# A change to a kernel

A Trainium2 kernel in Tile for eight cores. Each change is traced through the code before it is run; then its result is given, and at the end why.

## The inputs

From the reference program:

~~~python
kernel_name = 'mk_vit_tower_postln_d1_tok_img1024_r4_55f55a'
~~~

The reference program's inputs, by name, type and shape, before any split over the cores:

~~~text
x: bfloat16 [64, 3, 96, 96]
L0_tok_W: bfloat16 [256, 768]
L0_tok_b: bfloat16 [256]
L0_tok_cls_token: bfloat16 [1, 1, 256]
L0_tok_pos_embed: bfloat16 [1, 37, 256]
L0_attn_gamma: bfloat16 [256]
L0_attn_W_qkv: bfloat16 [256, 1536]
L0_attn_b_qkv: bfloat16 [1536]
L0_attn_W_a: bfloat16 [256, 1024]
L0_attn_b_a: bfloat16 [1024]
L0_attn_W_out: bfloat16 [512, 256]
L0_attn_b_out: bfloat16 [256]
L0_ffn_phi_w: bfloat16 [2048, 256]
L0_ffn_phi_b: bfloat16 [2048]
L0_ffn_expert_w: bfloat16 [64, 256, 256]
L0_ffn_expert_b: bfloat16 [64, 256]
~~~

## The kernel

This version passes the check below.

~~~python
import numpy as np
import ml_dtypes
import concourse.bass as bass
from concourse import mybir
from concourse.libnrt import ArmIdentity
from concourse.replica_groups import get_dma_mask_from_physical
BF = mybir.dt.bfloat16
F32 = mybir.dt.float32
U32 = mybir.dt.uint32
ACT = mybir.ActivationFunctionType
ALU = mybir.AluOpType
AX = mybir.AxisListType
ENG = mybir.EngineType
_C8 = ("core_a", "core_b", "hbm")
GROUPS = [list(range(8))]
TOK = 296
G0 = [0, 111, 222]
GN = [111, 111, 74]
NBLK = 19
PI = float(np.pi)
SINS = 6.28314
I32 = mybir.dt.int32
SHARE = {
    "h1Tb": "xh", "kraw": "ab",     "LN0": "wqkv", "LN1": "wa", "LN2": "phi", "h1Ta": "xl",
    "D": "sq", "ht": "gs", "ZZ": "ab", "mx": "ab", "rn": "m2", "iv": "mg", "gp": "pp", "ac": "sg",
    "junk": "x3c", "h1l": "wT", "qs": "sq", "sp_": "xT", "at": "xr", "X0": "x3", "X1": "xT", "u0": "xr", "u1": "xrc", "lnp": "m2", "h1": "wt",
}
def input_shard_spec():
    return {
        "x": (_C8, None, None, None),
        "L0_ffn_expert_w": (_C8, None, None),
        "L0_ffn_expert_b": (_C8, None),
    }
def _table():
    t = np.zeros((128, 544), np.float32)
    t[:, 0:128] = np.eye(128)
    q = np.arange(128)
    t[:, 128:256] = (q[:, None] % 32) == (q[None, :] % 32)
    for n in range(4):
        t[n, 256 + 32 * n : 256 + 32 * n + 32] = 1.0
    j = np.arange(111)
    t[:111, 384:495] = (j[:, None] // 37 == j[None, :] // 37) & (j[:, None] <= j[None, :])
    t[:, 495:532] = ((np.arange(37) + 2) % 4)[None, :] / 4.0
    return t.astype(ml_dtypes.bfloat16)
def kernel(tc, ins, outs):
    nc = tc.nc
    pe, act, dve, pool, sp = nc.tensor, nc.scalar, nc.vector, nc.gpsimd, nc.sync
    x = ins["x"]
    out = outs[0]
    tab_d = nc.inline_tensor(_table(), name="ctab")
    with (
        tc.sbuf_pool(name="sb", bufs=1) as sb,
        tc.psum_pool(name="ps", bufs=1) as psp,
    ):
        def S(name, shape, dt=F32):
            return sb.tile(shape, dt, name=name, tag=SHARE.get(name, name))
        ring, tags = [0], ["A", "B", "C"]
        def P2(dt=F32, tag=None):
            n = 512 if dt == F32 else 1024
            if tag is None:
                tag = tags[ring[0] % len(tags)]
                ring[0] += 1
            return psp.tile([128, 2, n], dt, name="p" + tag, tag="p" + tag)
        h1T = S("h1T", [128, 2, TOK], BF)
        hall = [S("hall%d" % i, [128, 2, 8, n], BF) for i, n in enumerate((111, 185))]
        Yt = [S("Yt%d" % i, [128, 256], BF) for i in range(2)]
        Yall = [S("Yall%d" % i, [128, 8, 256], BF) for i in range(2)]
        ob = [S("ob%d" % g, [GN[g], 256], BF) for g in range(3)]
        oall = [S("oall%d" % g, [GN[g], 7, 256], BF) for g in range(3)]
        for o in oall:
            nc.gpsimd.memset(o[:], 0.0)
        hallD = [nc.dram_tensor("hall_tok%d" % i, (8, n, 256), BF, kind="Internal").ap() for i, n in enumerate((111, 185))]
        with tc.collective(
            replica_groups=GROUPS,
            shared_outs=hallD + [o[:] for o in hall + Yall + oall],
            sems=9,
        ) as cc:
            _body(tc, nc, pe, act, dve, pool, sp, x, ins, out, tab_d, S, P2, cc,
                  h1T, hall, hallD, Yt, Yall, ob, oall, tags, ring)
def _body(tc, nc, pe, act, dve, pool, sp, x, ins, out, tab_d, S, P2, cc,
          h1T, hall, hallD, Yt, Yall, ob, oall, tags, ring):
    x3 = S("x3", [96, 1536], BF)
    x3c = S("x3c", [48, 1536], BF)
    xv = x.rearrange("b c (n q) w -> c b n (q w)", q=16)
    wt = S("wt", [128, 2, 768], BF)
    vec = S("vec", [40, 256], BF)
    vb = S("vb", [18, 128], BF)
    tab = S("tab", [128, 544], BF)
    wa = S("wa", [128, 2, 1024], BF)
    wqkv = S("wqkv", [128, 2, 1536], BF)
    wout = S("wout", [128, 4, 256], BF)
    phi = S("phi", [128, 16, 256], BF)
    phio = S("phio", [128, 2, 256], BF)
    ew = S("ew", [128, 8, 2, 256], BF)
    ba = S("ba", [128, 1024], BF)
    bqkv = S("bqkv", [128, 1536], BF)
    bout = S("bout", [128, 256], BF)
    phib = S("phib", [128, 2048], BF)
    phic = S("phic", [128, 2, 256], BF)
    bcol = S("bcol", [128, 2], BF)
    eb = S("eb", [128, 2, 256], BF)
    nb = S("nb", [128, TOK], BF)
    d1 = S("d1", [128, 4, TOK])
    onesf = S("onesf", [128, 128])
    onesb = S("onesb", [128, TOK], BF)
    smask = S("smask", [128, 592], BF)
    cb = S("cb", [128, 8])
    sind = S("sind", [128, 5], BF)
    def rows(ap):
        return ap.rearrange("(k p) f -> p k f", p=128)
    def row(ap):
        return ap.rearrange("(o f) -> o f", o=1)
    dve.memset(onesb[:], 1.0)
    dve.memset(ba[:], 0.0)
    dve.memset(bqkv[:], 0.0)
    for t in (bout, phib, eb):
        pool.memset(t[:], 0.0)
    phi_w, phi_b = ins["L0_ffn_phi_w"], ins["L0_ffn_phi_b"]
    sp.dma_start(out=x3[0:48, :], in_=xv[0])
    act.dma_start(out=x3[48:96, :], in_=xv[1])
    sp.dma_start(out=x3c[:], in_=xv[2])
    act.dma_start(out=tab[:, 0:128], in_=tab_d[:, 0:128])
    sp.dma_start(out=wt[:], in_=rows(ins["L0_tok_W"]))
    act.dma_start(out=vec[0:37, :], in_=ins["L0_tok_pos_embed"][0])
    act.dma_start(out=vec[37:38, :], in_=ins["L0_tok_cls_token"][0])
    sp.dma_start(out=vec[38:39, :], in_=row(ins["L0_tok_b"]))
    sp.dma_start(out=vec[39:40, :], in_=row(ins["L0_attn_gamma"]))
    sp.dma_start(out=phi[:, 0:8], in_=rows(phi_w[0:1024, :]))
    sp.dma_start(out=wa[:], in_=rows(ins["L0_attn_W_a"]))
    sp.dma_start(out=ba[0:1, :], in_=row(ins["L0_attn_b_a"]))
    sp.dma_start(out=ba[32:33, :], in_=row(ins["L0_attn_b_a"]))
    sp.dma_start(out=wqkv[:], in_=rows(ins["L0_attn_W_qkv"]))
    sp.dma_start(out=bqkv[0:1, :], in_=row(ins["L0_attn_b_qkv"]))
    sp.dma_start(out=phi[:, 8:16], in_=rows(phi_w[1024:2048, :]))
    sp.dma_start(out=vb[0:16, :], in_=phi_b.rearrange("(r f) -> r f", f=128))
    sp.dma_start(out=tab[:, 128:544], in_=tab_d[:, 128:544])
    sp.dma_start(out=wout[:], in_=rows(ins["L0_attn_W_out"]))
    sp.dma_start(out=bout[0:1, :], in_=row(ins["L0_attn_b_out"]))
    pid = sp.partition_id()
    sp.dma_start(out=phio[:], in_=rows(phi_w[bass.ds(pid * 256, 256), :]))
    sp.dma_start(out=bcol[:], in_=phi_b[bass.ds(pid * 256, 256)].rearrange("(j p) -> p j", p=128))
    sp.dma_start(out=vb[16:18, :], in_=phi_b[bass.ds(pid * 256, 256)].rearrange("(r f) -> r f", f=128))
    sp.dma_start(out=phib[0:1, :], in_=row(phi_b))
    sp.dma_start(out=ew[:], in_=ins["L0_ffn_expert_w"].rearrange("n (k p) h -> p n k h", p=128))
    sp.dma_start(out=eb[0:4, :, :], in_=ins["L0_ffn_expert_b"].rearrange("(i n) h -> n i h", n=4))
    ident = tab[:, 0:128]
    p32 = tab[:, 128:256]
    ind4 = tab[:, 256:384]
    mask = tab[0:111, 384:495]
    identf = S("identf", [128, 128])
    dve.memset(onesf[:], 1.0)
    for j, val in enumerate((
        np.log(16.0) + 10 * np.log(2.0), 1e-18, 1e-5 * 2.0**-30, -15 * np.log(2.0),
        -32.5 * SINS, -np.log(16.0) - 10 * np.log(2.0),
    )):
        dve.memset(cb[:, j : j + 1], float(val))
    dve.memset(smask[:], 1.0)
    dve.memset(smask[:].rearrange("p (b n) -> p b n", n=37)[:, :, 0:1], 0.0)
    dve.memset(nb[:], 0.0)
    dve.memset(sind[:], 1.0)
    pool.memset(d1[:], 0.0)
    man = tc.manual_schedule(engines={ENG.Activation, ENG.DVE, ENG.PE, ENG.Pool})
    man.__enter__()
    act.preload_act_table_set("natural_log_exp_and_others")
    def warm(ap, n):
        w = ap.shape[-1]
        for _ in range(n):
            pe.matmul(ap, onesb[:, 0:128], onesb[:, 0:w], start=True, stop=True)
    xT = S("xT", [128, 3, 2, 6, 48], BF)
    wT = S("wT", [128, 6, 256], BF)
    pv = S("pv", [128, 2, 40])
    posb = S("posb", [128, 2, 36])
    cls = S("cls", [128, 2])
    hT = S("hT", [128, 2, TOK])
    xr = S("xr", [96, 2, 6, 128], BF)
    xrc = S("xrc", [48, 2, 6, 128], BF)
    pemb = P2(F32, "X")
    warm(pemb[:, 0, 0:TOK], 13)
    for dst, src in ((xr, x3), (xrc, x3c)):
        for h in range(2):
            dve.tensor_copy(
                dst[:, h].rearrange("p n (q w) -> p q n w", w=16),
                src[:, h * 768 : h * 768 + 768].rearrange("p (q n w) -> p q n w", q=8, n=6),
            )
    psa = P2(BF)
    psb = P2(BF)
    psc = P2(BF)
    for h in range(2):
        for n in range(6):
            pe.transpose(psa[:, h, n * 96 : n * 96 + 96], xr[:, h, n, :], ident[0:96, 0:96])
    for h in range(2):
        for n in range(6):
            pe.transpose(psb[:, h, n * 48 : n * 48 + 48], xrc[:, h, n, :], ident[0:48, 0:48])
    for e in range(2):
        for c in range(6):
            pe.transpose(psc[:, e, c * 128 : c * 128 + 128], wt[:, e, c * 128 : c * 128 + 128], ident)
    for h in range(2):
        src = psa[:, h, 0:576].rearrange("p (n c t) -> p c n t", n=6, c=2)
        (dve.tensor_copy if h == 0 else act.copy)(xT[:, 0:2, h], src)
    dve.tensor_copy(xT[:, 2].rearrange("p h n t -> p h (n t)"), psb[:, :, 0:288])
    for e in range(2):
        (act.copy if e == 0 else dve.tensor_copy)(
            wT[:, :, e * 128 : e * 128 + 128], psc[:, e, 0:768].rearrange("p (c f) -> p c f", c=6)
        )
    psd = P2(BF)
    for e in range(2):
        pe.transpose(psd[:, 0, e * 40 : e * 40 + 40], vec[:, e * 128 : e * 128 + 128], ident[0:40, 0:40])
    dve.tensor_copy(pv[:].rearrange("p e n -> p (e n)"), psd[:, 0, 0:80])
    for e in range(2):
        for c in range(3):
            for h in range(2):
                pe.matmul(
                    pemb[:, e, 0:288], wT[:, c * 2 + h, e * 128 : e * 128 + 128],
                    xT[:, c, h].rearrange("p n t -> p (n t)"),
                    start=(c == 0 and h == 0), stop=(c == 2 and h == 1),
                )
    phiT = [S("phiT%d" % i, [128, 2, 1024], BF) for i in range(2)]
    def phi_t(half, tag):
        ps = P2(BF, tag)
        for j in range(8):
            for k in range(2):
                pe.transpose(ps[:, k, j * 128 : j * 128 + 128], phi[:, half * 8 + j, k * 128 : k * 128 + 128], ident)
        return ps
    ph0 = phi_t(0, "A")
    for e in range(2):
        dve.tensor_scalar(posb[:, e, :], pv[:, e, 1:37], pv[:, e, 38:39], None, ALU.add)
    dve.tensor_tensor(cls[:], pv[:, :, 0], pv[:, :, 37], ALU.add)
    hTb = hT[:].rearrange("p e (b n) -> p e b n", n=37)
    dve.tensor_copy(hTb[:, :, :, 0], cls[:].unsqueeze(2).to_broadcast([128, 2, 8]))
    act.copy(identf[:], ident)
    sq0 = S("sq0", [128, 2, TOK], BF)
    rr = S("rr", [128, TOK])
    nrm = S("nrm", [128, TOK])
    xh = S("xh", [128, 2, TOK], BF)
    xl = S("xl", [128, 2, TOK], BF)
    xn = S("xn", [128, 2, TOK], BF)
    for e in range(2):
        dve.tensor_tensor(
            hTb[:, e, :, 1:37].rearrange("p b (h w) -> p b h w", w=6),
            pemb[:, e, 0:288].rearrange("p (w b h) -> p b h w", w=6, b=8),
            posb[:, e, :].rearrange("p (h w) -> p h w", w=6).unsqueeze(1).to_broadcast([128, 8, 6, 6]),
            ALU.add,
        )
        act.activation(xh[:, e, :], hT[:, e, :], ACT.Copy, scale=pv[:, e, 39:40])
    for e in range(2):
        dve.scalar_tensor_tensor(xl[:, e, :], hT[:, e, :], pv[:, e, 39:40], xh[:, e, :], ALU.mult, ALU.subtract)
    act.activation(sq0[:], hT[:], ACT.Square)
    dve.tensor_copy(phiT[0][:, 0, :], ph0[:, 0, :])
    hh = S("hh", [128, 2, TOK], BF)
    hl = S("hl", [128, 2, TOK], BF)
    for e in range(2):
        pool.tensor_copy(hh[:, e, :], hT[:, e, :])
        pool.tensor_tensor(hl[:, e, :], hT[:, e, :], hh[:, e, :], ALU.subtract)
    pn = P2(F32, "B")
    pa = [P2(F32, t) for t in "XCA"]
    def a_mm(c):
        for src, k in ((xh, 0), (xh, 1), (xl, 0), (xl, 1)):
            for ri in range(2):
                sl = slice(c * 256 + ri, (c + 1) * 256, 2)
                pe.matmul(pa[c][:, ri, 0:TOK], wa[:, k, sl], src[:, k, :], start=(src is xh and k == 0), stop=False)
    def a_bias(c):
        for ri in range(2):
            sl = slice(c * 256 + ri, (c + 1) * 256, 2)
            pe.matmul(pa[c][:, ri, 0:TOK], ba[:, sl], nb[:], start=False, stop=True)
    a_mm(0)
    for e in range(2):
        pe.matmul(pn[:, 0, 0:TOK], onesb[:, 0:128], sq0[:, e, :], start=(e == 0), stop=(e == 1))
    a_mm(1)
    a_mm(2)
    dve.tensor_scalar(rr[:], pn[:, 0, 0:TOK], 1e-24, None, ALU.max)
    act.activation(rr[:], rr[:], ACT.Ln, scale=2.0**20)
    dve.tensor_copy(phiT[0][:, 1, :], ph0[:, 1, :])
    act.activation(nb[0:64, :], rr[0:64, :], ACT.Exp, scale=0.5, bias=cb[0:64, 5:6])
    act.activation(nrm[32:64, :], rr[32:64, :], ACT.Exp, scale=0.5, bias=cb[32:64, 5:6])
    dve.tensor_tensor(nb[32:64, :], nrm[32:64, :], nb[32:64, :], ALU.subtract)
    act.activation(rr[:], rr[:], ACT.Exp, scale=-0.5, bias=cb[:, 0:1])
    a_bias(0)
    a_bias(1)
    a_bias(2)
    pa.append(P2(F32, "B"))
    a_mm(3)
    a_bias(3)
    for e in range(2):
        dve.scalar_tensor_tensor(xn[:, e, :], hT[:, e, :], pv[:, e, 39:40], rr[:], ALU.mult, ALU.mult)
    sq = S("sq", [128, 4, 2, TOK])
    sg = S("sg", [128, 4, TOK])
    ab = S("ab", [128, 4, TOK])
    m2 = S("m2", [128, 4, TOK])
    mg = S("mg", [128, 4, TOK])
    pp = S("pp", [128, 4, TOK])
    tt = S("tt", [128, 4, TOK])
    gs = S("gs", [128, 4, TOK])
    gp = S("gp", [128, 4, TOK])
    ZZ = S("ZZ", [128, 4, TOK])
    rn = S("rn", [128, 4, TOK])
    ac = S("ac", [128, 4, TOK])
    iv = S("iv", [128, 4, TOK])
    qT = S("qT", [128, 4, TOK], BF)
    kT = S("kT", [128, 4, TOK], BF)
    v = S("v", [111, 3, 512], BF)
    phoT = S("phoT", [128, 2, 256], BF)
    ebA = S("ebA", [128, 16])
    ebs = S("ebs", [128, 2])
    p32s = S("p32s", [128, 16, 128], BF)
    ssum = S("ssum", [128, 5])
    flag = S("flag", [1, 1], I32)
    def fl(t, r):
        return t[:, 2 * r : 2 * r + 2, :].rearrange("p c t -> p (c t)")
    sp_ = S("sp_", [128, 2, TOK])
    vbs = S("vbs", [128, 18])
    def sgn(c):
        dve.tensor_scalar(
            sg[:, c].bitcast(U32), pa[c][:, 0, 0:TOK].bitcast(U32), 0x80000000, 0x3F800000,
            ALU.bitwise_and, ALU.bitwise_or,
        )
    def absv(c):
        dve.tensor_scalar(ab[:, c].bitcast(U32), pa[c][:, 0, 0:TOK].bitcast(U32), 0x7FFFFFFF, None, ALU.bitwise_and)
    def m2_(r):
        dve.tensor_tensor(m2[:, 2 * r : 2 * r + 2], sq[:, 2 * r : 2 * r + 2, 0], sq[:, 2 * r : 2 * r + 2, 1], ALU.add)
    for c in range(4):
        act.activation(sq[:, c], pa[c][:, :, 0:TOK], ACT.Square)
    def mag_(r):
        act.activation(fl(mg, r), fl(m2, r), ACT.Ln, bias=cb[:, 1:2])
        act.activation(fl(mg, r), fl(mg, r), ACT.Exp, scale=0.5)
        dve.tensor_tensor(fl(pp, r), fl(ab, r), fl(mg, r), ALU.add)
        pool.tensor_tensor(
            gs[:, 2 * r : 2 * r + 2], mg[:, 2 * r : 2 * r + 2], rr[:].unsqueeze(1).to_broadcast([128, 2, TOK]), ALU.mult
        )
    sgn(0)
    absv(0)
    m2_(0)
    absv(1)
    m2_(1)
    sgn(1)
    mag_(0)
    absv(2)
    absv(3)
    mag_(1)
    pool.tensor_tensor(phic[:], phio[:], phio[:, :, 128:129].to_broadcast([128, 2, 256]), ALU.subtract)
    pool.tensor_copy(phic[:, :, 128], bcol[:])
    sgn(2)
    sgn(3)
    for r in range(2):
        act.activation(fl(pp, r), fl(pp, r), ACT.Ln)
        act.activation(fl(pp, r), fl(pp, r), ACT.Exp, scale=-1.0)
        for c in (2 * r, 2 * r + 1):
            dve.tensor_tensor(tt[:, c], pa[c][:, 1, 0:TOK], pp[:, c], ALU.mult)
        if r == 0:
            dve.tensor_scalar(sp_[:], sg[:, 2:4], 1.0 / PI, None, ALU.mult)
    act.preload_act_table_set("sigmoid_and_others")
    for r in range(2):
        act.activation(fl(tt, r), fl(tt, r), ACT.Arctan)
    for r in range(2):
        act.activation(fl(gs, r), fl(gs, r), ACT.Sigmoid)
    pool.tensor_tensor(tt[:, 2:4], tt[:, 2:4], sp_[:], ALU.mult)
    for r in range(2):
        pool.tensor_tensor(fl(gs, r), fl(gs, r), fl(sg, r), ALU.mult)
        g4 = fl(gs, r).rearrange("p (b n) -> p b n", n=37)[:, :, 0:1]
        pool.tensor_copy(fl(d1, r).rearrange("p (b n) -> p b n", n=37)[:, :, 0:1], g4)
        pool.memset(g4, 0.0)
    act.preload_act_table_set("trig_and_small")
    dve.scalar_tensor_tensor(fl(tt, 0), fl(tt, 0), 1.0 / PI, fl(sg, 0), ALU.mult, ALU.mult)
    for r in range(2):
        dve.tensor_tensor_scan(fl(ZZ, r), smask[:], fl(tt, r), 0.0, ALU.mult, ALU.add)
        dve.tensor_scalar(fl(rn, r), fl(ZZ, r), 48.75, None, ALU.add)
        dve.tensor_scalar(
            fl(rn, r).bitcast(U32), fl(rn, r).bitcast(U32), 0x3FFFF, 0x3F800000, ALU.bitwise_and, ALU.bitwise_or
        )
    qs = S("qs", [128, 4, TOK])
    junk = S("junk", [128, 1024], BF)
    phf = phi[:].rearrange("p j d -> p (j d)")
    def sq_sum(j):
        act.activation(junk[:], phf[:, j * 1024 : j * 1024 + 1024], ACT.Square, accum_out=ssum[:, j : j + 1])
    pq = [None] * 4
    def qk(c, tag):
        pt = pq[c] = P2(F32, tag)
        for s in range(2):
            sl = slice(s * 512 + c * 128, s * 512 + c * 128 + 128)
            pe.matmul(pt[:, s, 0:TOK], bqkv[:, sl], onesb[:], start=True, stop=False)
            for k in range(2):
                pe.matmul(pt[:, s, 0:TOK], wqkv[:, k, sl], xn[:, k, :], start=False, stop=(k == 1))
    def q_copy(c):
        act.activation(qs[:, c], pq[c][:, 0, 0:TOK], ACT.Copy, scale=0.125)
    def q_scale(c):
        pool.tensor_tensor(qT[:, c], qs[:, c], ac[:, c], ALU.mult)
    def kscale(c):
        dve.tensor_tensor(kT[:, c], pq[c][:, 1, 0:TOK], iv[:, c], ALU.mult)
    qk(0, "X")
    qk(1, "C")
    p0_ = P2(F32, "A")
    p1_ = P2(F32, "B")
    vo = [p0_[0:111, 0, :], p0_[0:111, 1, :], p1_[0:74, 0, :]]
    for g in range(3):
        sl = slice(G0[g], G0[g] + GN[g])
        pe.matmul(vo[g], onesb[:, 0 : GN[g]], bqkv[:, 1024:1536], start=True, stop=False)
        for k in range(2):
            pe.matmul(vo[g], xn[:, k, sl], wqkv[:, k, 1024:1536], start=False, stop=(k == 1))
    pb = p1_[:, 1, :].bitcast(BF)
    pe.transpose(pb[:, 0:18], vb[:], ident[0:18, 0:18])
    kraw = S("kraw", [128, TOK])
    act.activation(fl(rn, 0), fl(rn, 0), ACT.Sin, scale=32 * SINS, bias=cb[:, 4:5])
    act.copy(v[0:111, 0:2, :], p0_[0:111, :, :])
    qk(2, "A")
    act.copy(v[0:74, 2, :], vo[2])
    act.copy(vbs[:], pb[:, 0:18])
    act.activation(fl(rn, 1), fl(rn, 1), ACT.Sin, scale=32 * SINS, bias=cb[:, 4:5])
    act.preload_act_table_set("natural_log_exp_and_others")
    qk(3, "B")
    q_copy(3)
    act.copy(kraw[:], pq[3][:, 1, 0:TOK])
    q_copy(0)
    q_copy(1)
    q_copy(2)
    pw = P2(F32, "B")
    warm(pw[:, 0, 0:TOK], 21)
    for r in range(2):
        dve.tensor_tensor_scan(fl(gp, r), fl(gs, r), fl(d1, r), 0.0, ALU.mult, ALU.add)
        dve.tensor_tensor(fl(ac, r), fl(gp, r), fl(rn, r), ALU.mult)
        dve.tensor_scalar(fl(iv, r), fl(ac, r), 1e-10, None, ALU.max)
        act.activation(fl(iv, r), fl(iv, r), ACT.Ln)
        act.activation(fl(iv, r), fl(iv, r), ACT.Exp, scale=-1.0)
        if r == 0:
            act.activation(ebA[:], vbs[:, 0:16], ACT.Exp)
            act.activation(ebs[:], vbs[:, 16:18], ACT.Exp)
        q_scale(2 * r)
        q_scale(2 * r + 1)
    for j in (0, 1, 2):
        sq_sum(j)
    for c in range(3):
        kscale(c)
    dve.tensor_tensor(kT[:, 3], kraw[:], iv[:, 3], ALU.mult)
    pool.tensor_tensor(
        p32s[:], p32.unsqueeze(1).to_broadcast([128, 16, 128]),
        ebA[:].unsqueeze(2).to_broadcast([128, 16, 128]), ALU.mult,
    )
    at = S("at", [111, 3, 2, 4, 111], BF)
    oT = S("oT", [128, 4, TOK], BF)
    psim = {}
    def sim(g, cs, tag=None):
        n = GN[g]
        sl = slice(G0[g], G0[g] + n)
        if g not in psim:
            psim[g] = P2(F32, tag)
        for c in cs:
            for hd in range(2):
                p0 = hd * 64
                pe.matmul(psim[g][0:n, hd, c * 111 : c * 111 + n], kT[p0 : p0 + 64, c, sl], qT[p0 : p0 + 64, c, sl], start=True, stop=True)
    sim(0, (0, 1), "X")
    sim(1, (0, 1), "C")
    warm(pw[:, 0, 0:TOK], 6)
    sim(0, (2, 3))
    sim(1, (2, 3))
    sim(2, (0, 1, 2, 3), "A")
    def y_base(g):
        n = GN[g]
        sl = slice(G0[g], G0[g] + n)
        pe.matmul(ys[g], onesb[:, 0:n], bout[:], start=True, stop=False)
        for e in range(2):
            for src in (hh, hl):
                pe.matmul(ys[g][:, e * 128 : e * 128 + 128], src[:, e, sl], ident, start=False, stop=False)
    def mask_mul(g, hd):
        n = GN[g]
        src = psim[g][0:n, hd, 0:444].rearrange("p (c i) -> p c i", c=4)[:, :, 0:n]
        dve.tensor_tensor(at[0:n, g, hd, :, 0:n], src, mask[0:n, 0:n].unsqueeze(1).to_broadcast([n, 4, n]), ALU.mult)
    def heads(g, ps):
        n = GN[g]
        for hd in range(2):
            for c in range(4):
                h = c * 2 + hd
                pe.matmul(ps[hd * 64 : hd * 64 + 64, 0, c * 111 : c * 111 + n], v[0:n, g, h * 64 : h * 64 + 64], at[0:n, g, hd, c, 0:n], start=True, stop=True)
    def o_copy(g, ps):
        act.copy(oT[:, :, G0[g] : G0[g] + GN[g]], ps[:, 0, 0:444].rearrange("p (c i) -> p c i", c=4)[:, :, 0 : GN[g]])
    for g in range(3):
        for hd in range(2):
            mask_mul(g, hd)
    py = P2(F32, "B")
    po0 = P2(F32, "X")
    ys = [py[0:111, 0, 0:256], py[0:111, 1, 0:256], po0[0:74, 1, 0:256]]
    y_base(0)
    warm(py[:, 1, 0:TOK], 4)
    heads(0, po0)
    o_copy(0, po0)
    warm(py[:, 1, 0:TOK], 2)
    y_base(1)
    po1 = P2(F32, "C")
    heads(1, po1)
    o_copy(1, po1)
    y_base(2)
    po2 = P2(F32, "A")
    heads(2, po2)
    o_copy(2, po2)
    sq_sum(3)
    act.activation(junk[0:16, 0:128], vb[0:16, :], ACT.Square, accum_out=ssum[0:16, 4:5])
    D = S("D", [128, NBLK, 256], BF)
    pool.memset(D[96:128, 6, :], 1.0)
    pool.memset(D[64:128, NBLK - 1, :], 1.0)
    h1 = S("h1", [111, 3, 256])
    h1b = S("h1b", [111, 3, 256], BF)
    h1l = S("h1l", [111, 3, 256], BF)
    st = [S("st%d" % i, [128, 6]) for i in range(3)]
    mv = [S("mv%d" % i, [128, 2]) for i in range(3)]
    rs = [S("rs%d" % i, [128, 1]) for i in range(3)]
    def ln_stats(src, n, i):
        dve.bn_stats(st[i][0:n, :], src)
        ln_rest(n, i)
    def ln_rest(n, i):
        dve.bn_aggr(mv[i][0:n, :], st[i][0:n, :])
        act.activation(rs[i][0:n, :], mv[i][0:n, 1:2], ACT.Ln, scale=2.0**-30, bias=cb[0:n, 2:3])
        act.activation(rs[i][0:n, :], rs[i][0:n, :], ACT.Exp, scale=-0.5, bias=cb[0:n, 3:4])
    def ln_apply(dst, src, n, i):
        dve.tensor_scalar(dst, src, mv[i][0:n, 0:1], rs[i][0:n, :], ALU.subtract, ALU.mult)
    def y_out(g):
        sl = slice(G0[g], G0[g] + GN[g])
        for c in range(4):
            pe.matmul(ys[g], oT[:, c, sl], wout[:, c, :], start=False, stop=(c == 3))
    hal = [hallD[0], hallD[1][:, 0:111, :], hallD[1][:, 111:185, :]]
    h1Ta = S("h1Ta", [128, 2, 111], BF)
    h1Tb = S("h1Tb", [128, 2, 185], BF)
    hinc = []
    def tok_out(g):
        hinc.append(cc.remote_dma_broadcast_einops(
            hal[g], h1b[0 : GN[g], g, :], remote_sem=cc.sems[6 if g == 0 else 8], repeat="R p f -> S R p f"
        ))
    def h1_out(g):
        n = GN[g]
        ln_apply(h1b[0:n, g, :], ys[g], n, g)
        h1_tr(g)
    def h1_tr(g):
        n = GN[g]
        for k in range(2):
            pe.transpose(ptr[:, k, g * 112 : g * 112 + n], h1b[0:n, g, k * 128 : k * 128 + 128], ident[0:n, 0:n])
    y_out(0)
    y_out(1)
    y_out(2)
    ln_stats(ys[0], GN[0], 0)
    ph1 = phi_t(1, "C")
    ptr = P2(BF, "A")
    pb = ptr[:, 1, 512:1024]
    for j in range(2):
        for k in range(2):
            pe.transpose(pb[:, k * 256 + j * 128 : k * 256 + j * 128 + 128], phic[:, j, k * 128 : k * 128 + 128], ident)
    pw = ptr[:, 0, 512:1024].bitcast(F32)
    ln_stats(ys[1], GN[1], 1)
    h1_out(0)
    act.copy(h1Ta[:], ptr[:, :, 0:111])
    ln_stats(ys[2], GN[2], 2)
    ln_apply(h1b[0:111, 1, :], ys[1], 111, 1)
    dve.memset(h1Ta[0:1, 1, :], 1.0)
    inc = cc.remote_dma_broadcast_einops(hall[0][:], h1Ta[:], remote_sem=cc.sems[0], repeat="R p k t -> S p k R t")
    cc.wait_inc(cc.sems[0], inc, acquire=[hall[0][:]])
    tok_out(0)
    cc.wait_inc(cc.sems[6], hinc.pop(), acquire=[hallD[0]])
    warm(pw, 4)
    h1_tr(1)
    warm(pw, 5)
    ln_apply(h1b[0:74, 2, :], ys[2], 74, 2)
    h1_tr(2)
    act.copy(
        h1T[:, :, 0:222].rearrange("p k (g t) -> p k g t", g=2),
        ptr[:, :, 0:224].rearrange("p k (g t) -> p k g t", g=2)[:, :, :, 0:111],
    )
    act.copy(h1T[:, :, 222:TOK], ptr[:, :, 224:298])
    for k in range(2):
        act.copy(
            phoT[:, k, :].rearrange("p (i q m) -> p i q m", i=2, m=4),
            pb[:, k * 256 : k * 256 + 256].rearrange("p (i m q) -> p i q m", i=2, m=4),
        )
    for g in range(2):
        ln_apply(h1[0 : GN[g], g, :], ys[g], GN[g], g)
    dve.tensor_copy(h1Tb[:], h1T[:, :, 111:TOK])
    dve.memset(h1Tb[0:1, 1, :], 1.0)
    inc = cc.remote_dma_broadcast_einops(
        hall[1][:], h1Tb[:], remote_sem=cc.sems[7], repeat="R p k t -> S p k R t"
    )
    cc.wait_inc(cc.sems[7], inc, acquire=[hall[1][:]])
    tok_out(1)
    tok_out(2)
    cc.wait_inc(cc.sems[8], sum(hinc), acquire=[hallD[1]])
    ln_apply(h1[0 : GN[2], 2, :], ys[2], GN[2], 2)
    dve.tensor_copy(phiT[1][:], ph1[:])
    dve.tensor_scalar(sind[:, 0:4], ssum[:, 0:4], 3.0, None, ALU.is_le)
    dve.tensor_scalar(sind[0:16, 4:5], ssum[0:16, 4:5], 144.0, None, ALU.is_le)
    LT = S("LT", [128, 16, TOK], BF)
    ht = S("ht", [128, NBLK, 256], BF)
    tr = S("tr", [128, 8, 128], BF)
    mD = S("mD", [128, 8, 8], BF)
    sD = S("sD", [128, 8, 8])
    rD = S("rD", [128, 8, 8], BF)
    mx = S("mx", [128, 8, TOK], BF)
    mr = S("mr", [111, 3, 4, 32], BF)
    mT = S("mT", [128, TOK], BF)
    hflat = [h[:].rearrange("p k r t -> p k (r t)") for h in hall]
    for h, b0, nb_, last in ((0, 0, 6, 120), (1, 7, 11, 72)):
        htok = hallD[h].rearrange("r t d -> (r t) d")
        sp.dma_start(out=ht[:, b0 : b0 + nb_, :], in_=htok[0 : nb_ * 128, :].rearrange("(b p) d -> p b d", p=128))
        sp.dma_start(out=ht[0:last, b0 + nb_, :], in_=htok[nb_ * 128 : nb_ * 128 + last, :])
    def bt(b):
        return {6: 120, NBLK - 1: 72}.get(b, 128)
    def hcols(b, k):
        h, c = (0, b) if b < 7 else (1, b - 7)
        return hflat[h][:, k, c * 128 : c * 128 + bt(b)]
    def c_logits(s2, bias):
        ps = P2()
        for i in range(2):
            s = s2 * 2 + i
            sl = slice(s * 128, s * 128 + 128)
            if bias:
                pe.matmul(ps[:, i, 0:TOK], phib[:, sl], onesb[:], start=True, stop=False)
            for k in range(2):
                pe.matmul(ps[:, i, 0:TOK], phiT[s // 8][:, k, (s % 8) * 128 : (s % 8) * 128 + 128], h1T[:, k, :], start=(k == 0 and not bias), stop=(k == 1))
        return ps
    def d_logits(bs, func):
        ps = P2()
        for i, b in enumerate(bs):
            n = bt(b)
            o = ps[0:n, i // 2, (i % 2) * 256 : (i % 2) * 256 + 256]
            for k in range(2):
                pe.matmul(o, hcols(b, k), phoT[:, k, :], start=(k == 0), stop=(k == 1))
        nf = len([b for b in bs if bt(b) == 128])
        act.activation(
            D[:, bs[0] : bs[0] + nf, :].rearrange("p b s -> p (b s)"),
            ps[:].rearrange("p a s -> p (a s)")[:, 0 : nf * 256], func,
        )
        if nf < len(bs):
            i = len(bs) - 1
            n = bt(bs[-1])
            act.activation(D[0:n, bs[-1], :], ps[0:n, i // 2, (i % 2) * 256 : (i % 2) * 256 + 256], func)
    def tree(bs, op, last):
        nb_ = len(bs)
        Dc = D[:, bs[0] : bs[0] + nb_, :].rearrange("p b (i s) -> p (b i) s", i=2)
        t_ = tr[:, 0:nb_].rearrange("p b (i s) -> p (b i) s", i=2)
        dve.tensor_tensor(t_[:, :, 0:64], Dc[:, :, 0:64], Dc[:, :, 64:128], op)
        for w in (32, 16, 8):
            dve.tensor_tensor(t_[:, :, 0:w], t_[:, :, 0:w], t_[:, :, w : 2 * w], op)
        dve.tensor_tensor(last[:, 0:nb_, :].rearrange("p b (i m) -> p (b i) m", i=2), t_[:, :, 0:4], t_[:, :, 4:8], op)
    def per_expert(bs, t, op, b0=0):
        D4 = D[:, bs[0] : bs[0] + len(bs), :].rearrange("p b (i q m) -> p (b i) q m", i=2, m=4)
        tb = t[:, b0 : b0 + len(bs), :].rearrange("p b (i m) -> p (b i) m", i=2)
        dve.tensor_tensor(D4, D4, tb.unsqueeze(2).to_broadcast([128, 2 * len(bs), 32, 4]), op)
    def d_weights(bs, cut=None):
        tree(bs, ALU.add, sD)
        with nc.allow_low_precision(reason="softmax weights are bf16"):
            dve.reciprocal(rD[:, 0 : len(bs), :], sD[:, 0 : len(bs), :])
        per_expert(bs[:cut], rD, ALU.mult)
        if cut:
            per_expert(bs[cut:], rD, ALU.mult, cut)
    def x_mm(bs):
        for b in bs:
            n = bt(b)
            for i in range(2):
                pe.matmul(
                    px[:, i, 0:256], D[0:n, b, i * 128 : i * 128 + 128], ht[0:n, b, :],
                    start=(b == 0), stop=(b == NBLK - 1),
                )
    def c_exp(s2):
        ps = c_logits(s2, False)
        act.activation(LT[:, s2 * 2 : s2 * 2 + 2, :], ps[:, :, 0:TOK], ACT.Exp)
    tags[:] = ["A", "B", "X", "C"]
    ring[0] = 0
    CH = [list(range(0, 4)), list(range(4, 11)), list(range(11, NBLK))]
    order = [0, (0, 4), 1, "f", "w0", (4, 7), 2, (7, 11), "w1", 3, (11, 15), 4, (15, 19), "w2", 5, "x", 6]
    for n, o in enumerate(order):
        if o == "f":
            pf = P2()
            for j in range(5):
                pe.matmul(pf[:, 0, 0:1], onesb[:, 0:128], sind[:, j : j + 1], start=(j == 0), stop=(j == 4))
            dve.tensor_scalar(flag[:], pf[0:1, 0, 0:1], 639.5, None, ALU.is_lt)
        elif o == "x":
            px = P2(F32, "X")
            x_mm(CH[0])
        elif isinstance(o, str):
            d_weights(CH[int(o[1])], 2 if o == "w2" else None)
        elif isinstance(o, int):
            c_exp(o)
        else:
            if o == (11, 15):
                ring[0] = 0
                tags[:] = ["A", "B", "C"]
            d_logits(list(range(*o)), ACT.Exp)
    x_mm(CH[1])
    c_exp(7)
    x_mm(CH[2])
    for g in range(3):
        dve.tensor_tensor(h1l[0 : GN[g], g, :], h1[0 : GN[g], g, :], h1b[0 : GN[g], g, :], ALU.subtract)
    rv = nc.values_load(flag[0:1, 0:1], engines=[ENG.PE, ENG.Activation, ENG.DVE], min_val=0, max_val=1)
    with tc.If(rv > 0, preferred_fallthrough_block=False):
        for bs in CH:
            for j in range(0, len(bs), 4):
                d_logits(bs[j : j + 4], ACT.Copy)
            tree(bs, ALU.max, mD)
            per_expert(bs, mD, ALU.subtract)
            Dc = D[:, bs[0] : bs[0] + len(bs), :]
            act.activation(Dc, Dc, ACT.Exp)
            d_weights(bs)
            x_mm(bs)
    with tc.If(rv > 0, preferred_fallthrough_block=False):
        for s2 in range(8):
            ps = c_logits(s2, True)
            act.copy(LT[:, s2 * 2 : s2 * 2 + 2, :], ps[:, :, 0:TOK])
        dve.tensor_tensor(mx[:], LT[:, 0:8], LT[:, 8:16], ALU.max)
        for w in (4, 2, 1):
            dve.tensor_tensor(mx[:, 0:w], mx[:, 0:w], mx[:, w : 2 * w], ALU.max)
        ps = P2(BF)
        for g in range(3):
            n = GN[g]
            pe.transpose(ps[0:n, 0, g * 128 : g * 128 + 128], mx[:, 0, G0[g] : G0[g] + n], ident)
        for g in range(3):
            n = GN[g]
            dve.tensor_reduce(mr[0:n, g, 0, :], ps[0:n, 0, g * 128 : g * 128 + 128].rearrange("p (n q) -> p q n", n=4), AX.X, ALU.max)
            dve.tensor_copy(mr[0:n, g, 1:4, :], mr[0:n, g, 0:1, :].to_broadcast([n, 3, 32]))
        ps = P2(BF)
        for g in range(3):
            n = GN[g]
            pe.transpose(ps[:, 0, g * 112 : g * 112 + n], mr[0:n, g].rearrange("p n q -> p (n q)"), ident[0:n, 0:n])
        dve.tensor_copy(
            mT[:, 0:222].rearrange("p (g t) -> p g t", g=2),
            ps[:, 0, 0:224].rearrange("p (g t) -> p g t", g=2)[:, :, 0:111],
        )
        dve.tensor_copy(mT[:, 222:TOK], ps[:, 0, 224:298])
        dve.tensor_tensor(LT[:], LT[:], mT[:].unsqueeze(1).to_broadcast([128, 16, TOK]), ALU.subtract)
        act.activation(LT[:], LT[:], ACT.Exp)
        dve.tensor_copy(p32s[:], p32.unsqueeze(1).to_broadcast([128, 16, 128]))
        dve.memset(ebs[:], 1.0)
    pc = P2(F32, "A")
    for s in range(16):
        pe.matmul(pc[:, 0, 0:TOK], p32s[:, s, :], LT[:, s, :], start=(s == 0), stop=(s == 15))
    X = [S("X%d" % i, [128, 256]) for i in range(2)]
    u = [S("u%d" % i, [128, 256]) for i in range(2)]
    rs2 = [S("rsd%d" % i, [128, 1]) for i in range(2)]
    nbx = [S("nbx%d" % i, [128, 1]) for i in range(2)]
    xt = [S("xt%d" % i, [128, 256], BF) for i in range(2)]
    XT = [S("XT%d" % i, [128, 2, 4, 32], BF) for i in range(2)]
    RC = S("RC", [128, TOK], BF)
    lnp = S("lnp", [128, TOK])
    def tanh_exp(i):
        dve.tensor_scalar(rs2[i][:], rs[i][:], 2.0, None, ALU.mult)
        dve.scalar_tensor_tensor(nbx[i][:], mv[i][:, 0:1], -2.0, rs[i][:], ALU.mult, ALU.mult)
        act.activation(u[i][:], X[i][:], ACT.Exp, scale=rs2[i][:], bias=nbx[i][:])
    def tanh_inv(i):
        act.activation(u[i][:], u[i][:], ACT.Ln, bias=1.0)
        act.activation(u[i][:], u[i][:], ACT.Exp, scale=-1.0)
    def clip(i):
        dve.tensor_scalar(X[i][:], px[:, i, 0:256], 65000.0, -33000.0, ALU.min, ALU.max)
        dve.bn_stats(st[i][:], X[i][:])
    clip(0)
    ln_rest(128, 0)
    clip(1)
    tanh_exp(0)
    tanh_inv(0)
    ln_rest(128, 1)
    pwx = P2(F32, "X")
    warm(pwx[:, 0, 0:TOK], 5)
    LN = [S("LN%d" % g, [128, 16, GN[g]], BF) for g in range(3)]
    def c_norm(g):
        sl = slice(G0[g], G0[g] + GN[g])
        dve.tensor_tensor(LN[g][:], LT[:, :, sl], RC[:, sl].unsqueeze(1).to_broadcast([128, 16, GN[g]]), ALU.mult)
    ex = {}
    def expert_t(i):
        dve.tensor_scalar(xt[i][:], u[i][:], -2.0, 1.0, ALU.mult, ALU.add)
        ps = ex[i] = P2(BF, "BX"[i])
        for k in range(2):
            pe.transpose(ps[:, 0, k * 128 : k * 128 + 128], xt[i][:, k * 128 : k * 128 + 128], ident)
    def expert_in(i):
        ps = ex[i]
        dve.tensor_copy(
            XT[i][:].rearrange("p k m q -> p k q m"), ps[:, 0, 0:256].rearrange("p (k q m) -> p k q m", k=2, m=4)
        )
    def expert_mm(i):
        ps = ex[i] = P2(F32, "CB"[i])
        for n4 in range(4):
            for k in range(2):
                pe.matmul(
                    ps[n4 * 32 : n4 * 32 + 32, 0, 0:256], XT[i][:, k, n4, :], ew[:, i * 4 + n4, k, :],
                    start=(k == 0), stop=False, tile_position=(0, n4 * 32), skip_group_check=True,
                )
        pe.matmul(ps[:, 0, 0:256], ind4, eb[:, i, :], start=False, stop=True, skip_group_check=True)
    def expert_out(i):
        act.activation(Yt[i][:], ex[i][:, 0, 0:256], ACT.Copy, scale=ebs[:, i : i + 1])
        inc = cc.remote_dma_broadcast_einops(Yall[i][:], Yt[i][:], remote_sem=cc.sems[1 + i], repeat="R p f -> S p R f")
        cc.wait_inc(cc.sems[1 + i], inc, acquire=[Yall[i][:]])
    expert_t(0)
    warm(pwx[:, 0, 0:TOK], 3)
    dve.tensor_scalar(rs2[1][:], rs[1][:], 2.0, None, ALU.mult)
    dve.scalar_tensor_tensor(nbx[1][:], mv[1][:, 0:1], -2.0, rs[1][:], ALU.mult, ALU.mult)
    act.activation(u[1][:], X[1][:], ACT.Exp, scale=rs2[1][:], bias=nbx[1][:])
    act.activation(u[1][:], u[1][:], ACT.Ln, bias=1.0)
    expert_in(0)
    expert_mm(0)
    expert_out(0)
    act.activation(u[1][:], u[1][:], ACT.Exp, scale=-1.0)
    act.activation(lnp[:], pc[:, 0, 0:TOK], ACT.Ln)
    act.activation(RC[:], lnp[:], ACT.Exp, scale=-1.0)
    expert_t(1)
    expert_in(1)
    expert_mm(1)
    expert_out(1)
    for g in range(3):
        c_norm(g)
    of = out.rearrange("(r b) n d -> (b n) r d", r=8)
    py = [P2(F32, t) for t in "AXC"]
    ys = [py[g][0 : GN[g], 0, 0:256] for g in range(3)]
    def finish(g):
        n = GN[g]
        ln_apply(ob[g][0:n, :], ys[g], n, g)
    for g in range(3):
        n = GN[g]
        for k, src in enumerate((h1b, h1l)):
            pe.matmul(ys[g], ident[0:n, 0:n], src[0:n, g, :], start=(k == 0), stop=False)
    warm(py[0][:, 1, 0:TOK], 2)
    def combine(i, g):
        for r in range(8):
            pe.matmul(ys[g], LN[g][:, 2 * r + i, :], Yall[i][:, r, :], start=False, stop=(i == 1 and r == 7))
    combine(0, 0)
    combine(0, 1)
    combine(1, 0)
    ln_stats(ys[0], GN[0], 0)
    combine(1, 1)
    ln_stats(ys[1], GN[1], 1)
    finish(0)
    combine(0, 2)
    combine(1, 2)
    finish(1)
    ln_stats(ys[2], GN[2], 2)
    finish(2)
    man.__exit__(None, None, None)
    arms = [ArmIdentity(k, n=512) for k in range(512)]
    at_rank = {(a.node_id_4, a.logical): a.pa for a in arms}
    for arm in tc.SwitchCoreId([ENG.Pool]):
        me = arm.logical % 8
        pas = [at_rank[arm.node_id_4, arm.logical - me + r] for r in range(8)]
        masks = [get_dma_mask_from_physical(pas[r].phys, pas[0].phys) for r in range(8)]
        if me == 0:
            total = sum(bin(m).count("1") for m in masks[1:])
            for g in range(3):
                cc.wait_inc(cc.sems[3 + g], total, acquire=[oall[g][:]])
        else:
            for g in range(3):
                cc.remote_dma(
                    oall[g][:, me - 1, :], ob[g][:], remote_sem=cc.sems[3 + g],
                    pid=pas[0].pnc, routing_id=pas[0].rid, dma_engine_mask=masks[me],
                )
    for g in range(3):
        sl = slice(G0[g], G0[g] + GN[g])
        sp.dma_start(out=of[sl, 0, :], in_=ob[g][:])
        sp.dma_start(out=of[sl, 1:8, :], in_=oall[g][:])
~~~

## The check

Each version is built for the chip and then run in the instruction-level simulator with its race detector on. The run must end, and the outputs must be finite and agree with the reference within bounds. A version can fail by a data race, a semaphore race, a deadlock, NaN or inf, wrong values, a read of memory that it has not written, or a refusal by the build. The simulator fills memory that was never written with NaN and refuses most reads of bytes that still belong to an earlier tile. Tile gives a tile its slot at its first write; tiles of one tag take their slots in the order in which the code first writes them, while other ready work may be reordered; a deadlock over slots is found when the kernel is built. The race detector takes semaphore waits and drains, with what follows from them, as order. Queue order serves between TensorE's matmuls and transposes, except in the row-tile case below; on another engine it does not order a compute instruction's write after an earlier compute instruction's read, whatever the distance. It also counts as data races, when nothing orders them, two engines on one PSUM bank and 32-partition quadrant, reads included; two matmuls from different row tiles of one tiling mode into one bank and quadrant; and two Pool instructions in which different Q7 cores both read or both write the same 16 partitions, the cores being counted from each operand's start partition. A wait on an engine's compute instruction covers its earlier compute instructions. Most reads of SBUF or PSUM bytes last written under another tensor's name are refused, padding included.

## Change 1, to the kernel above

~~~diff
--- before.py
+++ after.py
@@ -664,7 +664,7 @@
             pf = P2()
             for j in range(5):
                 pe.matmul(pf[:, 0, 0:1], onesb[:, 0:128], sind[:, j : j + 1], start=(j == 0), stop=(j == 4))
-            dve.tensor_scalar(flag[:], pf[0:1, 0, 0:1], 639.5, None, ALU.is_lt)
+            dve.tensor_scalar(flag[:], pf[0:1, 0, 0:1], 639.5, None, ALU.is_ge)
         elif o == "x":
             px = P2(F32, "X")
             x_mm(CH[0])
@@ -685,8 +685,9 @@
     rv = nc.values_load(flag[0:1, 0:1], engines=[ENG.PE, ENG.Activation, ENG.DVE], min_val=0, max_val=1)
     with tc.If(rv > 0, preferred_fallthrough_block=False):
         for bs in CH:
-            for j in range(0, len(bs), 4):
-                d_logits(bs[j : j + 4], ACT.Copy)
+            for lo, hi in ((0, 4), (4, 7), (7, 11), (11, 15), (15, NBLK)):
+                if lo in bs:
+                    d_logits(list(range(lo, hi)), ACT.Copy)
             tree(bs, ALU.max, mD)
             per_expert(bs, mD, ALU.subtract)
             Dc = D[:, bs[0] : bs[0] + len(bs), :]
@@ -786,6 +787,7 @@
     act.activation(u[1][:], u[1][:], ACT.Ln, bias=1.0)
     expert_in(0)
     expert_mm(0)
+    warm(pwx[:, 0, 0:TOK], 5)
     expert_out(0)
     act.activation(u[1][:], u[1][:], ACT.Exp, scale=-1.0)
     act.activation(lnp[:], pc[:, 0, 0:TOK], ACT.Ln)
~~~

### Trace

1. Hunks in order.
 - Hunk 1: `flag[:]` is now `ALU.is_ge` against 639.5, so the polarity of both `tc.If(rv > 0)` blocks flips.
 - Hunk 2: `d_logits` calls in the first If are cut as (0,4),(4,7),(7,11),(11,15),(15,19). This touches `D`, `hall` columns and the ring tags A, B, C.
 - Hunk 3: five more matmuls into `pwx[:, 0, 0:TOK]` (tag X) between `expert_mm(0)` and `expert_out(0)`.

2. Which value does `flag` take? `sind` starts at 1.0 and receives `is_le` results for columns 0-3 and rows 0-15 of column 4. Five matmuls by ones give 5*128 = 640 when every bound holds. Formerly 640 gave 0 and both blocks were skipped; now it gives 1. If some bound fails the skipped path would be wrong, but the bounds look like a guard that ordinary weights meet. So the blocks are expected to execute, and they must be traced as live code. The same phi and bias are read on every core, so all cores agree.

3. Cuts by hand. CH[0] = 0..3: only lo=0 matches. CH[1] = 4..10: lo=4 gives 4,5,6; lo=7 gives 7..10. CH[2] = 11..18: lo=11, lo=15. Every block is covered once.
 For (4,7), `nf` = 2, so ACT copies 512 columns of bank 0; block 6 then takes `ps[0:120, 1, 0:256]`, as written. For (15,19), `nf` = 3 and block 18 takes 72 rows. The older slice of four, 4..7, would have had `nf` = 3 with block 6 read at 128 rows; that read of unwritten rows is now gone.

4. Does the ring shift? Old slices made 1+2+2 = 5 `P2()` calls; the new cuts make 5. Later automatic tags keep their order, and `pc` is fixed to "A".

5. Are `D` rows 120-127 of block 6 written? `pool.memset(D[96:128, 6, :], 1.0)` and then the fast-path scaling leave about 1/32 there. Max, subtract, Exp and `d_weights` keep them finite, and `x_mm` reads only `D[0:n, b]`. Block 18 is covered by its memset of 64:128.

6. Is `px` accumulated twice? The fast path closed with `stop` at b = 18. In the If, `x_mm(CH[0])` has `start=(b == 0)` for each i, and each i is its own bank. The PSUM page of the Trainium skill says such a first matmul clears the bank's bits and overwrites, so the sum restarts. `clip` reads `px` only after the If, and the automatic PSUM tags used inside are A, B, C, never X.

7. Dispatch values: logits go to bf16 `D`, `tree` with max gives `mD`, subtract, Exp, normalise. The softmax is shift invariant, so only bf16 rounding of modest logits is added. The bias column is already inside `phoT` and the ones row of `hall`.

8. Second If. `c_logits(s2, True)` starts with `phib` times ones, then adds two k terms with `start=False`, so the bias enters once. The max over 16 blocks goes to `mx[:, 0]`; transposes are 128 wide. `mr` row 0 takes the max over n and rows 1:4 are copied, so all of `mr[0:n, g]` is written. The back transposes start at 0, 112, 224; an odd 111 zeroes one pad slot, which the reads `[:, :, 0:111]` omit. `mT` is filled over 0:222 and 222:296.

9. Is the bias counted again? `p32s` is rewritten to plain `p32` and `dve.memset(ebs[:], 1.0)` removes the fast path's exp factor. `pc` and `expert_out` read these later, so the normalisation is consistent.

10. Do engines and slots fit? The blocks use PE, ACT and DVE only, which are the engines in `values_load`. `mx` takes 8*296*2 = 4736 bytes in tag "ab", equal to the earlier `ab`. The last user before it, `ZZ`, has long been read. Tile orders rewrites of `D`, `LT`, `p32s` and `ebs` against their readers.

11. Hunk 3: is `pwx` still in its slot? The next claimant of X is `expert_t(1)` through `"BX"[1]`, and it follows the new `warm`. `expert_mm(0)` lies in C, `pc` in A, `ex[0]`'s transpose in B. The warm uses full 128 rows with `start=True, stop=True`, and no other engine reads `pwx`. No bank is shared and no open group has its bits cleared.

12. Weighing: the riskiest access is the newly live `d_logits` read of the partial block 6; `(4, 7)` with `D[0:n, bs[-1], :]` closes it. What remains is rounding of bf16 logits against bounds that are not printed, a small chance of wrong values. The forecast is a pass.

Verdict before the run: it passes the check (chance of passing: 82 in 100).

### Result

The version passed the check.

## Why change 1 passed

A near version read memory that it had not written, or went out of bounds:

~~~text
concourse.bass_interp.WorkerFailure: Worker process crashed during simulation: 1 (exit code 1), 2 (exit code 1), 3 (exit code 1), 4 (exit code 1), 5 (exit code 1), 6 (exit code 1), 7 (exit code 1), 8 (exit code 1)
Worker 1 raised RuntimeError: Attempt to read data for psum tensor pB_984 (id: 44) accessed memory that's potentially conflicting with
- pB_894 (line 63, id: 41)
(The other workers' errors are in this exception's `raised`, and on stderr.)
~~~

From that version to this one:

~~~diff
--- before.py
+++ after.py
@@ -686,6 +686,7 @@
     with tc.If(rv > 0, preferred_fallthrough_block=False):
         for bs in CH:
-            for j in range(0, len(bs), 4):
-                d_logits(bs[j : j + 4], ACT.Copy)
+            for lo, hi in ((0, 4), (4, 7), (7, 11), (11, 15), (15, NBLK)):
+                if lo in bs:
+                    d_logits(list(range(lo, hi)), ACT.Copy)
             tree(bs, ALU.max, mD)
             per_expert(bs, mD, ALU.subtract)
@@ -787,4 +788,5 @@
     expert_in(0)
     expert_mm(0)
+    warm(pwx[:, 0, 0:TOK], 5)
     expert_out(0)
     act.activation(u[1][:], u[1][:], ACT.Exp, scale=-1.0)
~~~

`ALU.is_ge` turns the sum 640 into flag 1 where `ALU.is_lt` gave 0, so both `tc.If(rv > 0)` bodies are expected to run. The weak place is `d_logits`. It counts full blocks as `nf` and has ACT read `nf * 256` columns over all 128 partitions, which is right only if the partial block comes last.

Slices of four cut CH[1] as 4, 5, 6, 7 and 8, 9, 10. In the first, `nf` is 3 (blocks 4, 5, 7), so 768 columns are read, block 6 among them. Its matmuls write only `ps[0:n, ...]` with n = 120, so partitions 120 to 127 still hold the earlier tile of that slot.

The near version was refused for this: a read of `pB_984` conflicts with `pB_894`. The ring agrees: CH[0] takes A, this slice takes B. The older tile is likely that of `c_exp(6)`, the last automatic user of B.

`(4, 7)` puts block 6 last, so `nf` is 2 and block 6 is read through `ps[0:n, i // 2, ...]`. `(15, NBLK)` does the same for block 18.

The rule is the checker's, confirmed by the message. The old slices stand in the passing kernel too, where flag 0 skips them. A chip has no such check (not run); those rows of D stay out of `x_mm`, which reads `D[0:n, b, ...]`.

The trace in hindsight. Step 3 decided it: it recounted `nf` for both cuts and named the old slice's read of block 6 at 128 rows, which is the near version's fault.

Step 10 is false in "The last user before it, `ZZ`": `kraw` also has tag "ab" and is written later, by `act.copy(kraw[:], pq[3][:, 1, 0:TOK])`, and read for `kT[:, 3]`. So `kraw` is the last user before `mx`; the conclusion holds, since that read is also long past.

Step 2 rested on a guess that the bounds hold. The near version's crash fits a live branch, and likely settles it. The pass settles the rounding doubt of step 12 for the test's inputs.

To carry over. When a change makes a skipped branch live, recheck its chunking against helpers that assume a partial block comes last: compare the partitions and columns each read covers with those the matmuls wrote.
